# A change to a kernel

A Trainium2 kernel in raw Bass. Each change is traced through the code before it is run; then its result is given, and at the end why.

## The inputs

The reference program's inputs, by name, type and shape:

~~~text
L0_attn_x: float32 [2, 1024, 256]
L0_attn_wq: float32 [256, 256]
L0_attn_wk: float32 [256, 256]
L0_attn_wv: float32 [256, 256]
L0_attn_wo: float32 [256, 256]
L0_attn_fq1_w: float32 [16, 16]
L0_attn_fq1_b: float32 [16]
L0_attn_fq2_w: float32 [16, 16]
L0_attn_fq2_b: float32 [16]
L0_attn_fk1_w: float32 [16, 16]
L0_attn_fk1_b: float32 [16]
L0_attn_fk2_w: float32 [16, 16]
L0_attn_fk2_b: float32 [16]
L0_attn_norm_w: float32 [16]
L0_ffn_ln1_w: float32 [256]
L0_ffn_wq: float32 [256, 2048]
L0_ffn_wk: float32 [256, 512]
L0_ffn_wv: float32 [256, 512]
L0_ffn_wo: float32 [2048, 256]
L0_ffn_ln2_w: float32 [256]
L0_ffn_gate_w: float32 [256, 8]
L0_ffn_w1: float32 [8, 256, 1024]
L0_ffn_w2: float32 [8, 1024, 256]
L0_ffn_w3: float32 [8, 256, 1024]
~~~

## The kernel

This version passes the check below. Parts that the changes do not touch are left out, as marked.

~~~python
from contextlib import ExitStack
import concourse.bass as bass
from concourse import mybir
F32 = mybir.dt.float32
F32R = mybir.dt.float32r
BF16 = mybir.dt.bfloat16
U32 = mybir.dt.uint32
ALU = mybir.AluOpType
ACT = mybir.ActivationFunctionType
AX = mybir.AxisListType
P = 128
D = 256
KB = D // P
BATCH, SEQ = 2, 1024
NT = BATCH * SEQ // P
TB = SEQ // P
DK = 16
HB = P // DK
NH, NKV, DH = 32, 8, 64
G = NH // NKV
E, F = 8, 1024
FB = F // P
TOPK = 2
NS = TOPK * NT + E - 1
UR = 3
assert NS % UR == 0
RUN = NS // UR
HALF = SEQ // 2
PAIRS = TB * (TB + 1) // 2
EPS = 1e-5
MASKED = -1e30
NCONST = 26
ROUTED = 13
NSEQ = NKV * BATCH
TILES = NSEQ * TB
PLACES = {(0, "a"): "V1", (0, "b"): "H0", (1, "a"): "H1", (1, "b"): "H2", (2, "a"): "F0", (2, "b"): "F1", (3, "a"): "F2", (3, "b"): "V2"}
def item_at(t, place):
    n, ct = divmod(t, TB)
    name = PLACES.get((ct, place))
    if n >= NSEQ or name is None or (name[0] == "F" and n + 1 == NSEQ):
        return None
    if name[0] == "V":
        return n, "V", int(name[1]) - 1
    return (n, int(name[1]), 1) if name[0] == "H" else (n + 1, int(name[1]), 0)
ITEMS = [(0, i, 0) for i in range(3)] + [x for t in range(TILES) for x in (item_at(t, "a"), item_at(t, "b")) if x]
def blocks_before(t):
    n, ct = divmod(t, TB)
    return n * PAIRS + ct * (ct + 1) // 2
def third(t, p):
    blocks = t % TB + 1
    return range(blocks * p // 3, blocks * (p + 1) // 3)
def place_in_half(n, half):
    return 2 * HALF if half else n % 2 * HALF
def build(nc, a, out):
    ctx = ExitStack()
    with ctx:
        def sb(name, shape, dt=F32):
            return ctx.enter_context(nc.sbuf_tensor(name, shape, dt))
        def wait_alone(engine, sem, value):
            value = engine.to_reg(value)
            engine.wait_ge(S("constants_ready"), NCONST)
            engine.wait_ge(sem, value)
        def turned_bank(t, k):
            return wide[:, 2 * t + k, :] if t < 2 else bank[2 * (t - 2) + k][:]
        def item_bank(item):
            return wide[:, 1 + 2 * (ITEMS.index(item) % 2), :]
        def score_bank(h):
            return wide[:, 2 * (h % 2):2 * (h % 2) + 2, :].rearrange("p a b -> p (a b)")
        def x_pairs(x, s):
            return x[:].rearrange("p (b t) d -> p b t d", b=BATCH)[:, :, bass.ds(s, 1)].rearrange("p b o d -> p b (o d)")
        def x_part(x, part):
            return x[:].rearrange("p (b t) -> p b t", b=BATCH)[:, :, 1:TB] if part else x[:].rearrange("p (b t) -> p b t", b=BATCH)[:, :, 0:1]
        sems = {}
        def S(name):
            if name not in sems:
                sems[name] = ctx.enter_context(nc.semaphore(name))
            return sems[name]
        bank = [ctx.enter_context(nc.psum_tensor(f"bank{i}", [P, 512], F32)) for i in range(4)]
        wide = ctx.enter_context(nc.psum_tensor("wide", [P, 4, 512], F32))
# ... lines 80 to 83 left out
        ident = sb("ident", [P, P])
# ... lines 85 to 90 left out
        arena = sb("arena", [P, UR * 3 * KB * F])
        def part(at, n, pattern, **dims):
            return arena[:, at:at + n].rearrange(pattern, **dims)
        w_size = KB * F
# ... lines 95 to 112 left out
        at = 10 * KB * D
# ... lines 114 to 119 left out
        def pair_tile(i):
            n = KB * BATCH * P
            return spare[:, i * n:(i + 1) * n].rearrange("p (k b c) -> p k b c", k=KB, b=BATCH)
        at = 14336
        def stage1(i):
            n = KB * BATCH * P
            return arena[:, at + i * n:at + (i + 1) * n]
# ... lines 127 to 139 left out
        st6 = sb("st6", [P, BATCH, 6])
        mv = sb("mv", [P, BATCH, 2])
        ve = sb("ve", [P, BATCH])
        rstd = sb("rstd", [P, BATCH])
        aon = stage1(5).rearrange("p (b d) -> p b d", b=BATCH)
        rn = stage1(6).rearrange("p (b d) -> p b d", b=BATCH)
        ysum = sb("ysum", [P, BATCH])
        junk = stage1(7).rearrange("p (b d) -> p b d", b=BATCH)
        wq_g = sb("wq_g", [P, 2, KB, G * DH])
        wkv_g = sb("wkv_g", [P, 2, KB, 2 * DH])
        khi = sb("khi", [P, 3 * HALF], F32R)
        klo = sb("klo", [P, 3 * HALF], F32R)
        qhl = sb("qhl", [P, G, 3 * HALF], F32R)
        vT = sb("vT", [DH, SEQ])
        vt = sb("vt", [P, 2, TB, DH])
        probs = [part(i * G * SEQ, G * SEQ, "p (h m) -> p h m", h=G) for i in range(2)]
        nmax = sb("nmax", [P, 2, G])
        rsum = sb("rsum", [P, 2, G])
        rinv = sb("rinv", [P, 2, G])
        pT = [[part(2 * G * SEQ + (i * TB + m) * G * P, G * P, "p (o c) -> p (o c)", o=1) for m in range(TB)] for i in range(2)]
        turned = [bank[0], bank[1], bank[3]]
        oT = sb("oT", [P, 2, P])
        hss = sb("hss", [P, NT])
        hve = sb("hve", [P, NT])
        hrstd = sb("hrstd", [P, NT])
        hmean = sb("hmean", [P, NT, 2])
        stf = sb("stf", [P, NT, 6])
        hT = part(0, KB * NT * P, "p (k n) -> p k n", k=KB)
        squares = part(KB * NT * P, NT * D, "p (t d) -> p t d", t=NT)
        t_all = rT_all[:].rearrange("p k n -> p (k n)").rearrange("p (t c) -> p t c", t=NT)
        glog = sb("glog", [P, NT, E])
        gmax = sb("gmax", [P, NT])
        gsum = sb("gsum", [P, NT])
        top = sb("top", [P, NT, 8])
        topi = sb("topi", [P, NT, 8], U32)
        topf = sb("topf", [P, NT, TOPK])
        topw = sb("topw", [P, NT, TOPK])
        pick = sb("pick", [P, TOPK, E, NT])
        picked = sb("picked", [P, E, NT])
        upto = sb("upto", [P, E, NT])
        place = sb("place", [P, E, NT])
        full = sb("full", [P, E, NT])
        nslots = sb("nslots", [P, E])
# ... lines 183 to 207 left out
        xs = nc.dram_tensor("xs", (NS * P, D), F32, kind="Internal").ap()
        ys = nc.dram_tensor("ys", (NS * P, D), F32, kind="Internal").ap()
        block = ctx.enter_context(nc.Block())
        @block.sync
        def _(sp):
# ... lines 213 to 226 left out
            def load_group(g):
                sp.dma_start(wq_g[:, g % 2], wq_v[:, :, g * (G * DH):(g + 1) * (G * DH)]).then_inc(S(f"wq_loaded{g % 2}"), 16)
                sp.dma_start(wkv_g[:, g % 2, :, 0:DH], wk_v[:, :, g * DH:(g + 1) * DH]).then_inc(S(f"wk_loaded{g % 2}"), 16)
                sp.dma_start(wkv_g[:, g % 2, :, DH:2 * DH], wv_v[:, :, g * DH:(g + 1) * DH]).then_inc(S(f"wv_loaded{g % 2}"), 16)
            load_group(0)
            load_group(1)
            sp.wait_ge(S("rT_ready"), TB)
            for u in range(2):
                for g in range(NKV):
                    sp.dma_start(wo2[u * DH:(u + 1) * DH, g], wo_v[u][:, g]).then_inc(S("wo2_loaded"), 16)
            for g in range(2, NKV):
                sp.wait_ge(S("projected"), 6 * BATCH * (g - 1))
# ... lines 239 to 263 left out
        def _(gp):
            nc.gpsimd.memset(ident[:], 0.0).then_inc(S("constants_ready"), 1)
            nc.gpsimd.memset(tri[:], 1.0).then_inc(S("constants_ready"), 1)
            nc.gpsimd.memset(above[:], 0.0).then_inc(S("constants_ready"), 1)
# ... lines 268 to 280 left out
            nc.gpsimd.memset(starts[:], 0.0).then_inc(S("constants_ready"), 1)
            gp.wait_ge(S("constants_ready"), 14)
            nc.gpsimd.affine_select(out=ident[:], in_=ident[:], compare_op=ALU.not_equal, fill=1.0, base=0,
                                    pattern=[[-1, P]], channel_multiplier=1).then_inc(S("constants_ready"), 1)
# ... lines 285 to 291 left out
            nc.gpsimd.memset(starts[:, 0:NS:RUN], 1.0).then_inc(S("constants_ready"), 1)
            gp.wait_ge(S("constants_ready"), 20)
            nc.gpsimd.affine_select(out=headmask[:], in_=headmask[:], compare_op=ALU.is_ge, fill=0.0, base=DK - 1,
                                    pattern=[[DK, HB]], channel_multiplier=-1).then_inc(S("constants_ready"), 1)
            nc.gpsimd.tensor_copy(identb[:], ident[:]).then_inc(S("constants_ready"), 1)
            nc.gpsimd.tensor_copy(rep[:], ident[0:DK, 0:DK].rearrange("p (o e) -> p o e", o=1).to_broadcast([DK, HB, DK])).then_inc(S("constants_ready"), 1)
            nc.gpsimd.memset(vp[:], 0.0).then_inc(S("constants_ready"), 1)
            nc.gpsimd.memset(state[:], 0.0).then_inc(S("constants_ready"), 1)
            gp.wait_ge(S("constants_ready"), NCONST - 1)
            nc.gpsimd.tensor_scalar(bd[:], headmask[:].rearrange("p (h o) -> p h o", o=1).to_broadcast([P, HB, DK]), 1.0 / DK, None, ALU.mult).then_inc(S("constants_ready"), 1)
            def power(i, n, dst, src, asked, given):
                gp.wait_ge(S(asked), i + 1)
                nc.gpsimd.tensor_tensor(dst, src, neghalf[:].to_broadcast([P, n]), ALU.pow).then_inc(S(given), 1)
            def x_power(part):
                gp.wait_ge(S("ve_x"), part + 1)
                dst = x_part(hrstd, part)
                nc.gpsimd.tensor_tensor(dst, x_part(hve, part), neghalf[:].rearrange("p (o t) -> p o t", o=1).to_broadcast(dst.shape), ALU.pow).then_inc(S("rstd_x"), 1)
            x_power(0)
            def pair_step(s, front, back):
                if front:
                    gp.wait_ge(S("qT_ready"), s + 1)
                    if front and back:
                        gp.wait_ge(S("scores1"), 4 * s)
                    for b in range(BATCH):
                        nc.gpsimd.tensor_tensor(qx[:, 0, b], qT[:, 0, b:b + 1, :].to_broadcast([P, HB, P]),
                                                headmask[:].rearrange("p (h o) -> p h o", o=1).to_broadcast([P, HB, P]),
                                                ALU.mult).then_inc(S("qx0_ready"), 1)
                if back:
                    for name in ("ao", "x1", "y"):
                        power(s - 1, BATCH, rstd[:], ve[:], "ve_" + name, "rstd_" + name)
            pair_step(0, True, False)
            x_power(1)
            with gp.Fori(1, TB) as s:
                pair_step(s, True, True)
            pair_step(TB, False, True)
            gp.dma_start(xs.rearrange("(s p) d -> p s d", p=P), zeros[:].rearrange("p (o d) -> p o d", o=1).to_broadcast([P, NS, D])).then_inc(S("xs_zeroed"), 16)
            def double(n, half):
                i = n * 2 + half
                cols = slice(place_in_half(n, half), place_in_half(n, half) + HALF)
                gp.wait_ge(S("khi_ready"), i + 1)
                if i:
                    gp.wait_ge(S("k_doubled"), i)
                nc.gpsimd.tensor_copy(khi[DH:P, cols], khi[0:DH, cols]).then_inc(S("khi_doubled"), 1)
                gp.wait_ge(S("khi_doubled"), i + 1)
                gp.wait_ge(S("klo_ready"), i + 1)
                nc.gpsimd.tensor_copy(klo[DH:P, cols], klo[0:DH, cols]).then_inc(S("k_doubled"), 1)
            for n in range(NSEQ):
                for half in range(2):
                    double(n, half)
            gp.wait_ge(S("k_doubled"), 2 * NSEQ)
            power(0, NT, hrstd[:], hve[:], "ve_h", "rstd_h")
            gp.wait_ge(S("t_ready"), 1)
            gp.wait_ge(S("rows_known"), 1)
            gp.wait_ge(S("xs_zeroed"), 16)
            for t in range(NT):
                for k in range(TOPK):
                    nc.gpsimd.indirect_dma_start(out=xs, out_offset=bass.IndirectOffsetOnAxis(ap=rowi[:, k, t:t + 1], axis=0),
                                                 in_=t_all[:, t], in_offset=None).then_inc(S("xs_scattered"), 16)
            ys_v = ys.rearrange("(s p) d -> p s d", p=P)
            with gp.Fori(0, NS // UR) as it:
                for u in range(UR):
                    gp.wait_ge(S(f"y_ready{u}"), it + 1)
                    gp.dma_start(ys_v[:, bass.ds(it + u * RUN, 1)].rearrange("p o d -> p (o d)"), y_sb[u][:]).then_inc(S(f"ys_stored{u}"), 16)
            for u in range(UR):
                gp.wait_ge(S(f"ys_stored{u}"), 16 * (NS // UR))
            for t in range(NT):
                for k in range(TOPK):
                    nc.gpsimd.indirect_dma_start(out=yg[:, t, k], out_offset=None, in_=ys,
                                                 in_offset=bass.IndirectOffsetOnAxis(ap=rowi[:, k, t:t + 1], axis=0)).then_inc(S(f"gathered{t // 4}"), 16)
        @block.scalar
        def _(act):
            act.dma_start(x_all[:], a["L0_attn_x"].rearrange("b (t p) d -> p (b t) d", p=P)).then_inc(S("x_loaded"), 16)
            act.wait_ge(S("small_psum"), 1)
            nc.scalar.copy(smallr[:], bank[3][:, 4 * DK:4 * DK + 5]).then_inc(S("smallr_ready"), 1)
            act.wait_ge(S("smallr_ready"), 1)
            nc.scalar.activation(fbias_q[:], smallr[:, 0:1], ACT.Copy, scale=DK ** -0.5).then_inc(S("fbias_q_ready"), 1)
            act.wait_ge(S("fbias_q_ready"), 1)
            act.wait_ge(S("wT_psum"), 1)
            nc.scalar.copy(wvT, bank[2][:].rearrange("p (k d) -> p k d", k=KB)).then_inc(S("wT_ready"), 1)
            act.wait_ge(S("wT_psum"), 2)
            nc.scalar.activation(woT, bank[3][:].rearrange("p (k d) -> p k d", k=KB), ACT.Copy, scale=normw).then_inc(S("wT_ready"), 1)
            for n in range(4):
                act.wait_ge(S("wfeat_psum"), n + 1)
                nc.scalar.copy(wfeat[:, n], wide[:, n, :].rearrange("p (k d) -> p k d", k=KB)).then_inc(S("wfeat_ready"), 1)
            def whole(x):
                return x.rearrange("p k b c -> p (k b c)")
            def pair_step(s, front, back):
                if front:
                    act.wait_ge(S("xnT_psum"), s + 1)
                    if back:
                        act.wait_ge(S("v_psum"), s)
                    nc.scalar.copy(whole(xnT[:]), bank[3][:]).then_inc(S("xnT_ready"), 1)
                if back:
                    act.wait_ge(S("o_psum"), s)
# ... lines 386 to 398 left out
                if front:
# ... lines 400 to 415 left out
                    act.wait_ge(S("ktok_psum"), s + 1)
                    nc.scalar.copy(whole(ktok), bank[1][:]).then_inc(S("ktok_ready"), 1)
                if back:
                    tile = x_pairs(acc, s - 1)
# ... lines 420 to 443 left out
            pair_step(TB, False, True)
            def evacuate(item):
                n, i, half = item
                if i == "V":
                    return
                at = place_in_half(n, half)
                src = item_bank(item)
                act.wait_ge(S("projected"), n * 6 + half * 3 + i + 1)
                if i == 0:
                    nc.scalar.copy(khi[0:DH, at:at + HALF], src[0:DH]).then_inc(S("khi_ready"), 1)
                    nc.scalar.copy(vT[:, half * HALF:(half + 1) * HALF], src[DH:P]).then_inc(S("vT_ready"), 1)
                else:
                    for u in range(2):
                        ins = nc.scalar.activation(qhl[0:DH, 2 * (i - 1) + u, at:at + HALF], src[u * DH:(u + 1) * DH], ACT.Copy, scale=DH ** -0.5)
                    ins.then_inc(S("qhi_ready"), 1)
            def exponent(t, h):
                w = (t % TB + 1) * P
                act.wait_ge(S("nmax_ready"), G * t + h + 1)
                nc.scalar.activation(probs[t % 2][:, h, 0:w], score_bank(h)[:, 0:w], ACT.Exp, bias=nmax[:, t % 2, h:h + 1],
                                     accum_out=rsum[:, t % 2, h:h + 1]).then_inc(S("exp_done"), 1)
            def evacuate_part(t, p):
                for m in third(t, p):
                    j = blocks_before(t) + m
                    act.wait_ge(S("pT_psum"), j + 1)
                    nc.scalar.copy(pT[t % 2][m], turned[j % 3][:]).then_inc(S("pT_ready"), 1)
            nc.scalar.activation(junk[:, 0, 0:1], eps[:], ACT.Exp).then_inc(S("exp_loaded"), 1)
            act.wait_ge(S("exp_loaded"), 1)
            for i in range(3):
                evacuate((0, i, 0))
            for t in range(TILES + 2):
                scored, turning, weighing = t < TILES, 1 <= t <= TILES, t >= 2
                if t and item_at(t - 1, "b"):
                    evacuate(item_at(t - 1, "b"))
                if scored:
                    exponent(t, 0)
                if weighing:
                    act.wait_ge(S("o2_psum"), t - 1)
                    nc.scalar.copy(oT[:], bank[2][:, 0:2 * P].rearrange("p (j c) -> p j c", j=2)).then_inc(S("oT_ready"), 1)
                if turning:
                    evacuate_part(t - 1, 0)
                if scored:
                    exponent(t, 1)
                if item_at(t, "a"):
                    evacuate(item_at(t, "a"))
                if turning:
                    evacuate_part(t - 1, 1)
                if scored:
                    exponent(t, 2)
                if turning:
                    evacuate_part(t - 1, 2)
                if scored:
                    exponent(t, 3)
            act.wait_ge(S("acc_done"), BATCH * NKV * TB)
            for t in range(NT // 4):
                act.wait_ge(S("hT_psum"), 2 * t + 1)
                nc.scalar.copy(hT[:, 0, t * 4 * P:(t + 1) * 4 * P], turned_bank(t, 0)).then_inc(S("hT0_ready"), 1)
            for i in range(NT):
                ins = nc.scalar.activation(squares[:, i], acc[:, i], ACT.Square, accum_out=hss[:, i:i + 1])
            ins.then_inc(S("hss_ready"), 1)
# ... lines 503 to 507 left out
            def evacuate_slot(u, n):
                act.wait_ge(S("sT_psum"), n)
                for k in range(KB):
                    ins = nc.scalar.activation(sT[u][:, k], bank[3][:, k * P:(k + 1) * P], ACT.Copy, scale=ln2[:, k:k + 1])
                ins.then_inc(S("sT_ready"), 1)
            evacuate_slot(0, 1)
            with act.Fori(0, NS // UR) as it:
                for u in range(UR):
# ... lines 516 to 522 left out
                    act.wait_ge(S(f"ys_stored{u}"), 16 * it)
                    nc.scalar.copy(y_sb[u][:], bank[u][:, 0:D]).then_inc(S(f"y_ready{u}"), 1)
            for quarter in range(4):
                cols = slice(quarter * (NT // 4), (quarter + 1) * (NT // 4))
# ... lines 527 to 529 left out
        def _(v):
# ... lines 531 to 541 left out
            v.wait_ge(S("x_loaded"), 16)
            def x_statistics(part):
                tiles = [i for i in range(NT) if (i % TB > 0) == part]
                for i in tiles:
                    ins = nc.vector.bn_stats(stf[:, i], x_all[:, i])
                ins.then_inc(S("ve_x_st"), 1)
                v.wait_ge(S("ve_x_st"), part + 1)
                for i in tiles:
                    ins = nc.vector.bn_aggr(hmean[:, i], stf[:, i])
                ins.then_inc(S("ve_x_mv"), 1)
                v.wait_ge(S("ve_x_mv"), part + 1)
                nc.vector.tensor_scalar(x_part(hve, part), x_part(hmean[:, :, 1], part), EPS, None, ALU.add).then_inc(S("ve_x"), 1)
            x_statistics(0)
            v.wait_ge(S("rstd_x"), 1)
            def variance(i, src, name):
                for b in range(BATCH):
                    ins = nc.vector.bn_stats(st6[:, b], src[:, b])
                ins.then_inc(S(f"ve_{name}_st"), 1)
                wait_alone(v, S(f"ve_{name}_st"), i)
                for b in range(BATCH):
                    ins = nc.vector.bn_aggr(mv[:, b], st6[:, b])
                ins.then_inc(S(f"ve_{name}_mv"), 1)
                v.wait_ge(S(f"ve_{name}_mv"), i)
                nc.vector.tensor_scalar(ve[:], mv[:, :, 1], EPS, None, ALU.add).then_inc(S("ve_" + name), 1)
            def pair_step(s, front, back):
                def mask(half):
                    v.wait_ge(S("scores1"), 4 * s + half + 1)
                    nc.vector.tensor_tensor(sm[:, half // 2, half % 2],
                                            wide[:, 2 * (half % 2):2 * (half % 2) + 2].rearrange("p a (h c) -> p (a h) c", c=P),
                                            tri[:].rearrange("p (o c) -> p o c", o=1).to_broadcast([P, HB, P]), ALU.mult).then_inc(S("sm_ready"), 1)
                if front:
                    xt, means, stds = x_pairs(x_all, s), x_pairs(hmean, s), hrstd[:].rearrange("p (b t) -> p b t", b=BATCH)[:, :, bass.ds(s, 1)]
# ... lines 574 to 588 left out
                if front:
                    v.wait_ge(S("q1_ready"), s + 1)
                    v.wait_ge(S("q2_psum"), s + 1)
                    nc.vector.scalar_tensor_tensor(out=whole(qT), in0=bank[1][:], scalar=fbias[:, 1:2], in1=whole(q1s),
                                                   op0=ALU.add, op1=ALU.mult).then_inc(S("qT_ready"), 1)
                if back:
                    nc.vector.reciprocal(halves[0][:, 1], halves[1][:, 1]).then_inc(S("orstd_ready"), 1)
                    v.wait_ge(S("orstd_ready"), s)
                    nc.vector.tensor_tensor(whole(onT), bank[2][:], orstd[:], ALU.mult).then_inc(S("onT_ready"), 1)
                if front:
                    v.wait_ge(S("k1_ready"), s + 1)
                    v.wait_ge(S("k2_psum"), s + 1)
                    nc.vector.scalar_tensor_tensor(out=whole(kT), in0=bank[1][:], scalar=fbias[:, 3:4], in1=whole(k1s),
                                                   op0=ALU.add, op1=ALU.mult).then_inc(S("kT_ready"), 1)
                if back:
                    xb, yb = x_pairs(x_all, s - 1), x_pairs(acc, s - 1)
# ... lines 605 to 625 left out
                if back:
                    v.wait_ge(S("yss_ready"), s)
                    nc.vector.tensor_scalar(ve[:], ysum[:], 1.0 / D, EPS, ALU.mult, ALU.add).then_inc(S("ve_y"), 1)
                if front:
                    mask(2)
                if front:
# ... lines 632 to 634 left out
                    nc.vector.tensor_tensor(kvt.rearrange("p k b (h e) -> p (k b) h e", h=HB),
                                            bank[2][:].rearrange("p (k h e) -> p k h e", k=KB * BATCH, h=HB),
                                            headmask[:].rearrange("p (o h q) -> p o h q", o=1, q=1).to_broadcast([P, KB * BATCH, HB, DK]),
                                            ALU.mult).then_inc(S("kvt_ready"), 1)
                if front:
                    mask(3)
            def whole(x):
                return x.rearrange("p k b c -> p (k b c)")
            pair_step(0, True, False)
            v.wait_ge(S("rstd_x"), 2)
# ... lines 645 to 647 left out
            v.wait_ge(S("rT_psum"), TB)
            def low_part(item):
                n, i, half = item
                src = item_bank(item)
                at = 0 if i == "V" else place_in_half(n, half)
                if i == "V":
                    v.wait_ge(S("v2_psum"), 2 * n + half + 1)
                    nc.vector.tensor_copy(vt[:, n % 2, half * TB // 2:(half + 1) * TB // 2], src[:, 0:TB // 2 * DH].rearrange("p (t d) -> p t d", d=DH)).then_inc(S("v2_ready"), 1)
                elif i == 0:
                    v.wait_ge(S("khi_ready"), n * 2 + half + 1)
                    v.wait_ge(S("vT_ready"), n * 2 + half + 1)
                    nc.vector.tensor_tensor(klo[0:DH, at:at + HALF], src[0:DH], khi[0:DH, at:at + HALF].bitcast(F32), ALU.subtract).then_inc(S("klo_ready"), 1)
                else:
                    v.wait_ge(S("qhi_ready"), n * 4 + half * 2 + i)
                    for u in range(2):
                        h = 2 * (i - 1) + u
                        ins = nc.vector.scalar_tensor_tensor(out=qhl[DH:P, h, at:at + HALF], in0=src[u * DH:(u + 1) * DH], scalar=DH ** -0.5,
                                                             in1=qhl[0:DH, h, at:at + HALF].bitcast(F32), op0=ALU.mult, op1=ALU.subtract)
                    ins.then_inc(S("qlo_ready"), 1)
            def maximum(t, h):
                w = (t % TB + 1) * P
                v.wait_ge(S("scores2"), G * t + h + 1)
                nc.vector.tensor_reduce(nmax[:, t % 2, h:h + 1], score_bank(h)[:, 0:w], AX.X, ALU.max, negate=True).then_inc(S("nmax_ready"), 1)
            def normalise(t, h):
                c, w = G * t + h, (t % TB + 1) * P
                v.wait_ge(S("exp_done"), c + 1)
                nc.vector.reciprocal(rinv[:, t % 2, h:h + 1], rsum[:, t % 2, h:h + 1]).then_inc(S("rinv_ready"), 1)
                v.wait_ge(S("rinv_ready"), c + 1)
                nc.vector.tensor_scalar(probs[t % 2][:, h, 0:w], probs[t % 2][:, h, 0:w], rinv[:, t % 2, h:h + 1], None,
                                        ALU.mult).then_inc(S("probs_ready"), 1)
            for i in range(3):
                low_part((0, i, 0))
            for t in range(TILES + 2):
                scored, weighing = t < TILES, t >= 2
                late = item_at(t - 1, "b") if t else None
                if late and late[1] == "V":
                    low_part(late)
                if scored:
                    maximum(t, 0)
                if late and late[1] != "V":
                    low_part(late)
                if 1 <= t <= TILES:
                    normalise(t - 1, 3)
                if scored:
                    maximum(t, 1)
                    normalise(t, 0)
                    maximum(t, 2)
                if item_at(t, "a"):
                    low_part(item_at(t, "a"))
                if scored:
                    normalise(t, 1)
                if weighing:
                    n, ct = divmod(t - 2, TB)
                    v.wait_ge(S("proj2"), t - 1)
                    at = acc[:, n % BATCH * TB + ct]
                    nc.vector.tensor_tensor(at, bank[2][:, 2 * P:2 * P + D], at, ALU.add).then_inc(S("acc_done"), 1)
                if scored:
                    maximum(t, 3)
                    normalise(t, 2)
            v.wait_ge(S("acc_done"), BATCH * NKV * TB)
            for t in range(NT // 4):
                v.wait_ge(S("hT_psum"), 2 * t + 2)
                nc.vector.tensor_copy(hT[:, 1, t * 4 * P:(t + 1) * 4 * P], turned_bank(t, 1)).then_inc(S("hT1_ready"), 1)
            v.wait_ge(S("hss_ready"), 1)
            nc.vector.tensor_scalar(hve[:], hss[:], 1.0 / D, EPS, ALU.mult, ALU.add).then_inc(S("ve_h"), 1)
            v.wait_ge(S("rstd_h"), 1)
            steps = [0]
            def step(ins):
                steps[0] += 1
                ins.then_inc(S("router_steps"), 1)
                v.wait_ge(S("router_steps"), steps[0])
            def over_experts(x):
                return x.rearrange("p (t o) -> p t o", o=1).to_broadcast([P, NT, E])
            v.wait_ge(S("logits_psum"), 1)
            logits = wide[:, 0, 0:NT * E].rearrange("p (t e) -> p t e", t=NT)
            step(nc.vector.tensor_tensor(glog[:], logits, over_experts(hrstd[:]), ALU.mult))
            step(nc.vector.tensor_reduce(gmax[:], glog[:], AX.X, ALU.max))
            nc.vector.tensor_tensor(glog[:], glog[:], over_experts(gmax[:]), ALU.subtract).then_inc(S("glog_ready"), 1)
            v.wait_ge(S("gexp_ready"), 1)
            step(nc.vector.tensor_reduce(gsum[:], glog[:], AX.X, ALU.add))
            step(nc.vector.reciprocal(gsum[:], gsum[:]))
            step(nc.vector.tensor_tensor(glog[:], glog[:], over_experts(gsum[:]), ALU.mult))
            for t in range(NT):
                ins = nc.vector.max(top[:, t], glog[:, t])
# ... lines 732 to 736 left out
            step(nc.vector.tensor_tensor(gsum[:], top[:, :, 0], top[:, :, 1], ALU.add))
            step(nc.vector.reciprocal(gmax[:], gsum[:]))
            step(nc.vector.tensor_tensor(topw[:], top[:, :, 0:TOPK], gmax[:].rearrange("p (t o) -> p t o", o=1).to_broadcast([P, NT, TOPK]), ALU.mult))
            for k in range(TOPK):
                ins = nc.vector.tensor_tensor(pick[:, k], experts[:].rearrange("p (e o) -> p e o", o=1).to_broadcast([P, E, NT]),
# ... lines 742 to 774 left out
            with v.Fori(0, NS // UR) as it:
                for u in range(UR):
                    slot = it * UR + u
                    for half in range(2):
                        v.wait_ge(S("relu_ready"), slot * 2 + half + 1)
                        v.wait_ge(S("gate_psum"), slot * 2 + half + 1)
                        nc.vector.tensor_tensor(gated[:, half * 4:half * 4 + 4].rearrange("p f c -> p (f c)"), wide[:, 2 + half, :], relu[half],
                                                ALU.mult).then_inc(S("gated_ready"), 1)
            for quarter in range(4):
                tiles = range(quarter * (NT // 4), (quarter + 1) * (NT // 4))
# ... lines 785 to 798 left out
                v.wait_ge(S("std_f"), quarter + 1)
                nc.vector.reciprocal(hrstd[:, tiles[0]:tiles[-1] + 1], hve[:, tiles[0]:tiles[-1] + 1]).then_inc(S("rstd_f"), 1)
                v.wait_ge(S("rstd_f"), quarter + 1)
                for i in tiles:
                    nc.vector.tensor_scalar(acc[:, i], acc[:, i], hmean[:, i, 0:1], hrstd[:, i:i + 1], ALU.subtract, ALU.mult).then_inc(S("fn_ready"), 1)
                for i in tiles:
                    v.wait_ge(S("fn_ready"), i + 1)
                    nc.vector.tensor_tensor(x_all[:, i], x_all[:, i], acc[:, i], ALU.add).then_inc(S("out_ready"), 1)
        @block.tensor
        def _(pe):
# ... lines 809 to 828 left out
            def pair_step(s, front, back):
                def turn(to, src, given):
                    for k in range(KB):
                        for b in range(BATCH):
                            ins = nc.tensor.transpose(to[:, (k * BATCH + b) * P:(k * BATCH + b + 1) * P], src(k, b), ident[:])
                    ins.then_inc(S(given), 1)
                def feature(to, n, given):
                    for f in range(KB):
                        for k in range(KB):
                            ins = mm(to[:, f * BATCH * P:(f + 1) * BATCH * P], wfeat[:, n, k, f * P:(f + 1) * P],
                                     xnT[:, k].rearrange("p b c -> p (b c)"), start=(k == 0), stop=(k == KB - 1))
                    ins.then_inc(S(given), 1)
                def score(half):
                    k, b = half // 2, half % 2
                    pe.wait_ge(S("qx0_ready" if k == 0 else "qx1_ready"), 2 * s + b + 1 if k == 0 else s + 1)
                    if back or half >= 2:
                        pe.wait_ge(S("sm_ready"), 4 * s + half - 1)
                    for j in range(2):
                        ins = mm(wide[:, 2 * b + j, :], kT[:, k, b], qx[:, k, b, j * 4:(j + 1) * 4].rearrange("p h c -> p (h c)"), start=True, stop=True)
                    ins.then_inc(S("scores1"), 1)
                def output(k):
                    for b in range(BATCH):
                        for m in range(3):
                            for j in range(4):
                                dst = bank[2][j * 32:(j + 1) * 32, (k * BATCH + b) * P:(k * BATCH + b + 1) * P]
                                if m == 0:
                                    mm(dst, state[:, k, b, j * 32:(j + 1) * 32], qT[:, k, b], start=True, stop=False)
                                else:
                                    ins = mm(dst, vpad[:, b, k, j, m - 1], sm[:, k, b, 2 * j + m - 1], start=False, stop=(m == 2))
                    return ins
# ... lines 859 to 932 left out
            pe.wait_ge(S("rT_ready"), TB)
            def wait_taken(item):
                n, i, half = item
                if i == "V":
                    pe.wait_ge(S("v2_ready"), 2 * n + half + 1)
                elif i == 0:
                    pe.wait_ge(S("klo_ready"), 2 * n + half + 1)
                else:
                    pe.wait_ge(S("qlo_ready"), 4 * n + 2 * half + i)
            def project(item):
                n, i, half = item
                before = ITEMS.index(item) - 2
# ... lines 945 to 958 left out
                for k in range(KB):
                    w = wkv_g[:, g % 2, k] if i == 0 else wq_g[:, g % 2, k, (i - 1) * P:i * P]
                    at = b * SEQ + half * HALF
                    ins = mm(to, w, rT_all[:, k, at:at + HALF], start=(k == 0), stop=(k == KB - 1))
                ins.then_inc(S("projected"), 1)
            def score(t, h):
                n, ct = divmod(t, TB)
                c = G * t + h
                if ct == 0 and h == 0:
                    pe.wait_ge(S("k_doubled"), n * 2 + 1)
                    pe.wait_ge(S("qlo_ready"), n * 4 + 1)
                if ct == 0 and h == 2:
                    pe.wait_ge(S("qlo_ready"), n * 4 + 2)
                if ct == TB // 2 and h == 0:
                    pe.wait_ge(S("k_doubled"), n * 2 + 2)
                    pe.wait_ge(S("qlo_ready"), n * 4 + 4)
                    for item in [x for x in ITEMS if x == (n, "V", 1) or x == (n + 1, 2, 0)]:
                        wait_taken(item)
                if c >= 2:
                    pe.wait_ge(S("exp_done"), c - 1)
                w = (ct + 1) * P
                at = place_in_half(n, ct >= TB // 2) + ct % (TB // 2) * P
                q = qhl[:, h, at:at + P]
                for half in range(1 if w <= HALF else 2):
                    lo, cols = place_in_half(n, half), min(w - half * HALF, HALF)
                    dst = wide[:, 2 * (h % 2) + half, 0:cols]
                    mm(dst, q, khi[:, lo:lo + cols], start=True, stop=False)
                    if half * HALF + cols == w:
                        mm(dst[:, cols - P:cols], identb[:], above[:], start=False, stop=False)
                    ins = mm(dst, q, klo[:, lo:lo + cols], start=False, stop=True)
                ins.then_inc(S("scores2"), 1)
            def turn_part(t, p):
                for m in third(t, p):
                    j = blocks_before(t) + m
                    if j >= 3:
                        pe.wait_ge(S("pT_ready"), j - 2)
                    if m == 0:
                        pe.wait_ge(S("probs_ready"), G * (t + 1))
                    for h in range(G):
                        ins = nc.tensor.transpose(turned[j % 3][:, h * P:(h + 1) * P], probs[t % 2][:, h, m * P:(m + 1) * P], ident[:])
                    ins.then_inc(S("pT_psum"), 1)
            def values(t):
                n, ct = divmod(t, TB)
                if t:
                    pe.wait_ge(S("acc_done"), t)
                for m in range(ct + 1):
                    pe.wait_ge(S("pT_ready"), blocks_before(t) + m + 1)
                    if m == ct and ct % (TB // 2) == 0:
                        pe.wait_ge(S("v2_ready"), 2 * n + 1 + ct // (TB // 2))
                    for u in range(2):
                        ins = mm(bank[2][u * DH:(u + 1) * DH, 0:2 * P], vt[:, n % 2, m], pT[t % 2][m][:, u * 2 * P:(u + 1) * 2 * P],
                                 start=(m == 0), stop=(m == ct))
                ins.then_inc(S("o2_psum"), 1)
            def project_out(t):
                if t == 0:
                    pe.wait_ge(S("wo2_loaded"), 16 * 2 * NKV)
                pe.wait_ge(S("oT_ready"), t + 1)
                for j in range(2):
                    ins = mm(bank[2][:, 2 * P:2 * P + D], oT[:, j], wo2[:, t // (BATCH * TB), j], start=(j == 0), stop=(j == 1))
                ins.then_inc(S("proj2"), 1)
            for i in range(3):
                project((0, i, 0))
            for t in range(TILES + 2):
                scored, turning, weighing = t < TILES, 1 <= t <= TILES, t >= 2
                if scored:
                    score(t, 0)
                if weighing:
                    values(t - 2)
                if scored:
                    score(t, 1)
                if turning:
                    turn_part(t - 1, 0)
                if item_at(t, "a"):
                    project(item_at(t, "a"))
                if scored:
                    score(t, 2)
                if turning:
                    turn_part(t - 1, 1)
                if weighing:
                    project_out(t - 2)
                if scored:
# ... lines 1040 to 1060 left out
            def turn_slot(u, n, loads):
                pe.wait_ge(S("sT_ready"), n)
                pe.wait_ge(S(f"xs_loaded{u}"), loads)
                for k in range(KB):
                    ins = nc.tensor.transpose(bank[3][:, k * P:(k + 1) * P], xs_sb[u][:, k * P:(k + 1) * P], ident[:])
                ins.then_inc(S("sT_psum"), 1)
# ... lines 1067 to 1090 left out
_INS = ["L0_attn_x", "L0_attn_wq", "L0_attn_wk", "L0_attn_wv", "L0_attn_wo", "L0_attn_fq1_w", "L0_attn_fq1_b", "L0_attn_fq2_w",
        "L0_attn_fq2_b", "L0_attn_fk1_w", "L0_attn_fk1_b", "L0_attn_fk2_w", "L0_attn_fk2_b", "L0_attn_norm_w", "L0_ffn_ln1_w",
        "L0_ffn_wq", "L0_ffn_wk", "L0_ffn_wv", "L0_ffn_wo", "L0_ffn_ln2_w", "L0_ffn_gate_w", "L0_ffn_w1", "L0_ffn_w2", "L0_ffn_w3"]
def kernel(**inputs):
# ... lines 1095 to 1099 left out
    for name in _INS:
        x = _np.ascontiguousarray(inputs[name])
        arrays[f"in_{name}"] = x
        aps[name] = nc.dram_tensor(f"in_{name}", x.shape, mybir.dt.from_np(x.dtype), kind="ExternalInput").ap()
    out = nc.dram_tensor("out_0", (BATCH, SEQ, D), F32, kind="ExternalOutput").ap()
# ... lines 1105 to 1108 left out
~~~

## The check

Each version is built for the chip and then run in the instruction-level simulator with its race detector on. The run must end, and the outputs must be finite and agree with the reference within bounds. A version can fail by a data race, a semaphore race, a deadlock, NaN or inf, wrong values, a read of memory that it has not written, or a refusal by the build. The simulator fills memory that was never written with NaN and refuses most reads of bytes that still belong to an earlier tile.

## Change 1, to the kernel above

~~~diff
--- before.py
+++ after.py
@@ -45,9 +45,9 @@
 ITEMS = [(0, i, 0) for i in range(3)] + [x for t in range(TILES) for x in (item_at(t, "a"), item_at(t, "b")) if x]
 def blocks_before(t):
     n, ct = divmod(t, TB)
-    return n * PAIRS + ct * (ct + 1) // 2
+    return n * (PAIRS + TB) + ct * (ct + 1) // 2 + ct
 def third(t, p):
-    blocks = t % TB + 1
+    blocks = t % TB + 2
     return range(blocks * p // 3, blocks * (p + 1) // 3)
 def place_in_half(n, half):
     return 2 * HALF if half else n % 2 * HALF
@@ -158,6 +158,15 @@
         rinv = sb("rinv", [P, 2, G])
         pT = [[part(2 * G * SEQ + (i * TB + m) * G * P, G * P, "p (o c) -> p (o c)", o=1) for m in range(TB)] for i in range(2)]
         turned = [bank[0], bank[1], bank[3]]
+        rbc = [part(2 * G * SEQ + 2 * TB * G * P + i * 2 * P, 2 * P, "p (j c) -> p j c", j=2) for i in range(2)]
+        spread = [part(2 * G * SEQ + 2 * TB * G * P + (2 + i) * 2 * P, 2 * P, "p (j c) -> p j c", j=2) for i in range(2)]
+        def turned_to(t, m):
+            src = turned[(blocks_before(t) + m) % 3]
+            if m == t % TB + 1:
+                return rbc[t % 2], src[:, 0:2 * P].rearrange("p (j c) -> p j c", j=2)
+            return pT[t % 2][m], src[:]
+        def evacuated(j):
+            return S("pT_odd" if j % 2 else "pT_even"), j // 2 + 1
         oT = sb("oT", [P, 2, P])
         hss = sb("hss", [P, NT])
         hve = sb("hve", [P, NT])
@@ -335,9 +344,24 @@
                 gp.wait_ge(S("khi_doubled"), i + 1)
                 gp.wait_ge(S("klo_ready"), i + 1)
                 nc.gpsimd.tensor_copy(klo[DH:P, cols], klo[0:DH, cols]).then_inc(S("k_doubled"), 1)
-            for n in range(NSEQ):
-                for half in range(2):
-                    double(n, half)
+            double(0, 0)
+            doubled = 1
+            for t in range(TILES + 1):
+                late, item = item_at(t - 1, "b") if t else None, item_at(t, "a")
+                if late and late[1] == 0:
+                    if t > 1:
+                        gp.wait_ge(S("rinv_spread"), t - 1)
+                    double(late[0], late[2])
+                    doubled += 1
+                if t:
+                    gp.wait_ge(S("k_doubled"), doubled)
+                    gp.wait_ge(S("rinv_ready"), t)
+                    nc.gpsimd.tensor_copy(spread[(t - 1) % 2].rearrange("p x (u d) -> p x u d", u=2),
+                                          rinv[:, (t - 1) % 2].rearrange("p (u x o) -> p x u o", x=2, o=1).to_broadcast([P, 2, 2, DH])).then_inc(S("rinv_spread"), 1)
+                if item and item[1] == 0:
+                    gp.wait_ge(S("rinv_spread"), t)
+                    double(item[0], item[2])
+                    doubled += 1
             gp.wait_ge(S("k_doubled"), 2 * NSEQ)
             power(0, NT, hrstd[:], hve[:], "ve_h", "rstd_h")
             gp.wait_ge(S("t_ready"), 1)
@@ -464,21 +488,19 @@
             def evacuate_part(t, p):
                 for m in third(t, p):
                     j = blocks_before(t) + m
-                    act.wait_ge(S("pT_psum"), j + 1)
-                    nc.scalar.copy(pT[t % 2][m], turned[j % 3][:]).then_inc(S("pT_ready"), 1)
+                    if j % 2 == 0:
+                        act.wait_ge(S("pT_psum"), j + 1)
+                        nc.scalar.copy(*turned_to(t, m)).then_inc(S("pT_even"), 1)
             nc.scalar.activation(junk[:, 0, 0:1], eps[:], ACT.Exp).then_inc(S("exp_loaded"), 1)
             act.wait_ge(S("exp_loaded"), 1)
             for i in range(3):
                 evacuate((0, i, 0))
             for t in range(TILES + 2):
-                scored, turning, weighing = t < TILES, 1 <= t <= TILES, t >= 2
+                scored, turning = t < TILES, 1 <= t <= TILES
                 if t and item_at(t - 1, "b"):
                     evacuate(item_at(t - 1, "b"))
                 if scored:
                     exponent(t, 0)
-                if weighing:
-                    act.wait_ge(S("o2_psum"), t - 1)
-                    nc.scalar.copy(oT[:], bank[2][:, 0:2 * P].rearrange("p (j c) -> p j c", j=2)).then_inc(S("oT_ready"), 1)
                 if turning:
                     evacuate_part(t - 1, 0)
                 if scored:
@@ -668,17 +690,16 @@
                 w = (t % TB + 1) * P
                 v.wait_ge(S("scores2"), G * t + h + 1)
                 nc.vector.tensor_reduce(nmax[:, t % 2, h:h + 1], score_bank(h)[:, 0:w], AX.X, ALU.max, negate=True).then_inc(S("nmax_ready"), 1)
-            def normalise(t, h):
-                c, w = G * t + h, (t % TB + 1) * P
-                v.wait_ge(S("exp_done"), c + 1)
-                nc.vector.reciprocal(rinv[:, t % 2, h:h + 1], rsum[:, t % 2, h:h + 1]).then_inc(S("rinv_ready"), 1)
-                v.wait_ge(S("rinv_ready"), c + 1)
-                nc.vector.tensor_scalar(probs[t % 2][:, h, 0:w], probs[t % 2][:, h, 0:w], rinv[:, t % 2, h:h + 1], None,
-                                        ALU.mult).then_inc(S("probs_ready"), 1)
+            def evacuate_part(t, p):
+                for m in third(t, p):
+                    j = blocks_before(t) + m
+                    if j % 2:
+                        v.wait_ge(S("pT_psum"), j + 1)
+                        nc.vector.tensor_copy(*turned_to(t, m)).then_inc(S("pT_odd"), 1)
             for i in range(3):
                 low_part((0, i, 0))
             for t in range(TILES + 2):
-                scored, weighing = t < TILES, t >= 2
+                scored, turning, weighing = t < TILES, 1 <= t <= TILES, t >= 2
                 late = item_at(t - 1, "b") if t else None
                 if late and late[1] == "V":
                     low_part(late)
@@ -686,16 +707,23 @@
                     maximum(t, 0)
                 if late and late[1] != "V":
                     low_part(late)
-                if 1 <= t <= TILES:
-                    normalise(t - 1, 3)
+                if turning:
+                    v.wait_ge(S("exp_done"), G * t)
+                    nc.vector.reciprocal(rinv[:, (t - 1) % 2], rsum[:, (t - 1) % 2]).then_inc(S("rinv_ready"), 1)
+                if weighing:
+                    v.wait_ge(S("o2_psum"), t - 1)
+                    v.wait_ge(*evacuated(blocks_before(t - 1) - 1))
+                    nc.vector.tensor_tensor(oT[:], bank[2][:, 0:2 * P].rearrange("p (j c) -> p j c", j=2), rbc[t % 2], ALU.mult).then_inc(S("oT_ready"), 1)
                 if scored:
                     maximum(t, 1)
-                    normalise(t, 0)
+                if turning:
+                    evacuate_part(t - 1, 0)
+                if scored:
                     maximum(t, 2)
                 if item_at(t, "a"):
                     low_part(item_at(t, "a"))
-                if scored:
-                    normalise(t, 1)
+                if turning:
+                    evacuate_part(t - 1, 1)
                 if weighing:
                     n, ct = divmod(t - 2, TB)
                     v.wait_ge(S("proj2"), t - 1)
@@ -703,7 +731,8 @@
                     nc.vector.tensor_tensor(at, bank[2][:, 2 * P:2 * P + D], at, ALU.add).then_inc(S("acc_done"), 1)
                 if scored:
                     maximum(t, 3)
-                    normalise(t, 2)
+                if turning:
+                    evacuate_part(t - 1, 2)
             v.wait_ge(S("acc_done"), BATCH * NKV * TB)
             for t in range(NT // 4):
                 v.wait_ge(S("hT_psum"), 2 * t + 2)
@@ -991,18 +1020,23 @@
                 for m in third(t, p):
                     j = blocks_before(t) + m
                     if j >= 3:
-                        pe.wait_ge(S("pT_ready"), j - 2)
+                        pe.wait_ge(*evacuated(j - 3))
                     if m == 0:
-                        pe.wait_ge(S("probs_ready"), G * (t + 1))
-                    for h in range(G):
-                        ins = nc.tensor.transpose(turned[j % 3][:, h * P:(h + 1) * P], probs[t % 2][:, h, m * P:(m + 1) * P], ident[:])
+                        pe.wait_ge(S("exp_done"), G * (t + 1))
+                    if m == t % TB + 1:
+                        pe.wait_ge(S("rinv_spread"), t + 1)
+                        for x in range(2):
+                            ins = nc.tensor.transpose(turned[j % 3][:, x * P:(x + 1) * P], spread[t % 2][:, x], ident[:])
+                    else:
+                        for h in range(G):
+                            ins = nc.tensor.transpose(turned[j % 3][:, h * P:(h + 1) * P], probs[t % 2][:, h, m * P:(m + 1) * P], ident[:])
                     ins.then_inc(S("pT_psum"), 1)
             def values(t):
                 n, ct = divmod(t, TB)
                 if t:
                     pe.wait_ge(S("acc_done"), t)
                 for m in range(ct + 1):
-                    pe.wait_ge(S("pT_ready"), blocks_before(t) + m + 1)
+                    pe.wait_ge(*evacuated(blocks_before(t) + m))
                     if m == ct and ct % (TB // 2) == 0:
                         pe.wait_ge(S("v2_ready"), 2 * n + 1 + ct // (TB // 2))
                     for u in range(2):
~~~

### Trace

1. The diff in order:
 - `blocks_before` and `third`: one extra block per query tile, ct+2 instead of ct+1.
 - New arena views `rbc` and `spread`; helpers `turned_to` and `evacuated` (semaphores `pT_even`, `pT_odd`).
 - GpSimd: `double` calls interleaved with copies `rinv` → `spread`, semaphore `rinv_spread`.
 - Scalar: evacuates even blocks only; the `oT` copy from bank[2] is removed.
 - Vector: `normalise` and `probs_ready` removed; odd blocks, one reciprocal per tile, and `oT` = bank[2] × `rbc`.
 - Tensor: new waits, and two transposes of `spread` as the last block.

2. Block numbering. PAIRS = 36 and TB = 8, so one sequence now has 44 blocks. Sum of ct+2 for ct 0..7 is 36+8 = 44. `blocks_before(1)` = 1+1 = 2, `blocks_before(7)` = 28+7 = 35, and 35+9 = 44 = `blocks_before(8)`. The thirds for 2 blocks are empty, {0}, {1}; for 9 blocks {0-2}, {3-5}, {6-8}. The `rbc` block m = ct+1 always falls in part 2. Numbering is contiguous.

3. Space. `probs` takes 0..8191 and `pT` 8192..16383. `rbc` occupies 16384..16895 and `spread` 16896..17407, inside the arena's 3·3·2·1024 = 18432. `stage1(i)` starts at 14336+512i, so `rbc` lies on `stage1(4)` and `spread` on `stage1(5)`, which is `aon`; `junk` at 17920 is clear. Could old `aon` reads still be running? The first write to `spread` waits `rinv_ready` 1, after exponents, after scores, after `pe.wait_ge(S("rT_ready"), TB)`, the end of all pair steps. The user of `stage1(4)` is not printed. The later expert-weight loads into the arena are not printed either; no guess is made about their waits.

4. Values. `values` leaves bank[2] row u·64+d, column x·128+c for head 2u+x. `spread[c, x, (u d)]` takes `rinv[c, (u x)]`, head 2u+x. Transposing `spread[:, x]` gives rows (u d), columns c, so `rbc[(u d), x, c]` matches the product in `oT`. Scaling after the value matmul is the same arithmetic. `rbc[t % 2]` in loop t belongs to tile t-2, the same parity as the writer's `rbc[t % 2]` for that tile.

5. Operand legality. The multiply has one PSUM input, bank[2], and one SBUF input; the Trainium skill's PSUM page allows VectorE at most one PSUM tensor input. The GpSimd copy touches only SBUF. Vector copies of turned banks write fp32 into SBUF. Shapes: [P,512] to [P,512], or [P,2,P] to [P,2,P]. Nothing is refused by these lines.

6. Evacuation semaphores. For even j, `pT_even` reaches j//2+1 after that block; for odd j, likewise `pT_odd`. Block 0: even 1; block 1: odd 1; block 43: odd 22. Each semaphore has one incrementing engine in increasing j. PE waits `evacuated(j - 3)` before rewriting bank j%3, and consecutive blocks use different banks, so Scalar and Vector reading j and j+1 do not share a bank. Each waits `pT_psum` j+1 first. No PSUM conflict follows.

7. Does `pT[t%2][m]` get rewritten by the other engine while still read? `values(t-2)` runs in PE loop t, and `turn_part(t)` in loop t+1. The PSUM page states matmuls complete in program order, so `pT_psum` for tile t implies those reads ended. `values` also waited the earlier writer, ordering write against write.

8. `probs` and `rsum`. Exponent of tile t overwrites slot t%2, last used by tile t-2, whose transposes run in PE loop t-1, before `score(t, 0)`. Scalar needs `nmax_ready`, which needs `scores2`, so the reads are finished, odd blocks included although Scalar no longer waits on them. For `rsum`, the reciprocal of tile t-2 leads to `rinv_ready`, `rinv_spread`, and PE's `rinv_spread` wait in the last block of tile t-2, before `score(t, 0)`. Part 2 of `turn_part` sits in unprinted lines of the PE loop, but block m = ct+1 carries the wait.

9. `rinv`, `spread` and `rbc` reuse. In loop t Vector writes `rinv[(t-1)%2]`; the old reader was GpSimd for tile t-3. In loop t-1 Vector waited `evacuated(blocks_before(t-2) - 1)`, the last block of tile t-3, whose transpose needed `rinv_spread` t-2. So that read is over, and so is PE's read of the old `spread`. For t = 1 and 2 the slots are first uses. `rbc` of tile t is written in loop t+1 after PE passed `project_out(t-2)`, which waits `oT_ready` t-1, after the old read. The same-engine read of an odd `rbc` block carries an explicit `pT_odd` wait.

10. `oT` and bank[2]. Vector writes `oT` in loop t; PE's `project_out(t-3)` read it in loop t-1, and Vector waited `proj2` t-2 there. `project_out` writes bank[2] only after `oT_ready`, and `values` waits `acc_done`, after the Vector read. Removing Scalar's copy removes its `o2_psum` wait; step 8 shows its later writes are ordered through PE.

11. GpSimd order. `double(0, 0)` first. t=1: late H0 item, `double(0, 1)`, then the copy for tile 0. t=2: copy for tile 1, then F0, `double(1, 0)`. Indices i run 0,1,2,... and total 1+16+15 = 32 = 2·NSEQ. At t = TILES `item_at` gives None for "a" and the last copy is made: 128 in all. The `k_doubled` wait with `doubled` is always reachable.

12. Can a cycle form? In loop 1 Vector does `maximum(1, 0)`, the late `low_part`, then the reciprocal; GpSimd's `double(0, 1)` needs only that `low_part` and Scalar's evacuation at the loop head. In a middle loop with 9 turned blocks, PE does score 1, turn 0-2, score 2, turn 3-5; Vector does maximum 1, evacuates its odd share, then maximum 2; Scalar evacuates part 0 after exponent 0. Score 2 needs `exp_done` for exponent 0, so it does not wait on part 0. Turn 3-5 needs part 0 evacuated by both, which comes earlier on each queue. Vector's wait on `o2_psum` precedes maximum 1, but PE's `values` precedes score 1 and needs only blocks evacuated in the loop before. In the last loops only `weighing` remains, and the last `acc_done` is 128. No cycle appears; the waits inside `project` are partly unprinted.

13. Weighing. No fault follows from the printed code. The riskiest new access is the reuse of `rinv`/`spread` across Vector, GpSimd and PE, closed by `v.wait_ge(*evacuated(blocks_before(t - 1) - 1))` with PE's `rinv_spread` wait. What remains is the new arena range against unprinted users, above all the later weight loads. The forecast is a pass.

Verdict before the run: it passes the check (chance of passing: 77 in 100).

### Result

The version passed the check. It also gave the right result on a Trainium2 chip.

## Why change 1 passed

A near version failed with a data race:

~~~text
RaceCondition: Serialization hazard (Pool instruction with Q7 core 0 writing SBUF partitions 64-79 then Pool instruction with Q7 core 4 writing SBUF partitions 64-79): the earlier instruction is Pool instruction #78 and engine Pool is only synchronized with Pool instructions through #77 when the current instruction issues; two Q7 cores both reading, or both writing, the same 16 SBUF partitions at the same time can corrupt data and hang the Pool engine (seen on trn2 hardware). Make the Pool engine wait for the earlier instruction's completion before it issues the current one.
Earlier instruction:
[cut]
~~~

From that version to this one:

~~~diff
--- before.py
+++ after.py
@@ -346,14 +346,21 @@
                 nc.gpsimd.tensor_copy(klo[DH:P, cols], klo[0:DH, cols]).then_inc(S("k_doubled"), 1)
             double(0, 0)
+            doubled = 1
             for t in range(TILES + 1):
                 late, item = item_at(t - 1, "b") if t else None, item_at(t, "a")
                 if late and late[1] == 0:
+                    if t > 1:
+                        gp.wait_ge(S("rinv_spread"), t - 1)
                     double(late[0], late[2])
+                    doubled += 1
                 if t:
+                    gp.wait_ge(S("k_doubled"), doubled)
                     gp.wait_ge(S("rinv_ready"), t)
                     nc.gpsimd.tensor_copy(spread[(t - 1) % 2].rearrange("p x (u d) -> p x u d", u=2),
                                           rinv[:, (t - 1) % 2].rearrange("p (u x o) -> p x u o", x=2, o=1).to_broadcast([P, 2, 2, DH])).then_inc(S("rinv_spread"), 1)
                 if item and item[1] == 0:
+                    gp.wait_ge(S("rinv_spread"), t)
                     double(item[0], item[2])
+                    doubled += 1
             gp.wait_ge(S("k_doubled"), 2 * NSEQ)
             power(0, NT, hrstd[:], hve[:], "ve_h", "rstd_h")
~~~

The easiest place to break was the Pool queue. `double` copies `khi[0:DH, cols]` into `khi[DH:P, cols]`, and likewise `klo`. Its output starts at partition 64, so Q7 core 0 writes partitions 64-79. The new copy into `spread` covers all partitions from 0, so core 4 writes 64-79. The two kinds now alternate on one queue. The rule comes from the message: two cores must not both read or both write the same 16 partitions at once, and Pool must wait for the earlier instruction's completion.

The near version lacked that wait. Its message reports core 0 writing, then core 4 writing, partitions 64-79, with Pool synchronized only through #77 when #78 was the earlier instruction. It does not name the pair; likely it is the `klo` copy of a `double` followed by a `spread` copy.

In this version `gp.wait_ge(S("k_doubled"), doubled)` stands before the `spread` copy. The count is exact: `doubled` is 1 after `double(0, 0)`, and each `double` adds one `k_doubled`. In the other direction, `gp.wait_ge(S("rinv_spread"), t - 1)` and `gp.wait_ge(S("rinv_spread"), t)` precede the later `double` calls. `rinv_ready` and `khi_ready` come from other engines and do not directly wait for the earlier Pool instruction.

The trace in hindsight. The forecast was right, but the trace did not close the real risk. Step 11 followed the Pool order and found the `k_doubled` wait "always reachable"; it asked whether the wait could be met, not what it orders between Q7 cores. Step 13 named `rinv`/`spread` reuse across engines as riskiest; the riskiest access was neighbouring Pool copies with different start partitions. The counts hold on recount: 44 blocks per sequence, 32 `double` calls, 128 `spread` copies. Two clauses of step 12 are too strong: at `t = TILES` the last tile is still turned, so more than `weighing` remains, and `values` also waits for `acc_done` and, at some blocks, `v2_ready`, both given in earlier loops. Its finding that no cycle appears stands.

Steps 3, 8 and 12 left doubts on unprinted lines: arena users, part 2 of `turn_part`, and `project`. The simulator pass settles these for that run; the correct chip result is separate evidence.

To carry over. When a change puts Pool compute instructions with different start partitions next to each other, count Q7 cores from each operand's start and check that a completion wait separates any two that share 16 partitions, in both directions.
